# A change to a kernel

A Trainium2 kernel in raw Bass. Each change is traced through the code before it is run; then its result is given, and at the end why.

## The inputs

From the reference program:

~~~python
kernel_name = 'mk_adj_resnorm_d4_adj_128_a78b43'
~~~

The reference program's inputs, by name, type and shape:

~~~text
x: float32 [32, 512, 128]
adj: float32 [512, 512]
L0_gnn_q: float32 [128, 128]
L0_gnn_k: float32 [128, 128]
L0_gnn_v: float32 [128, 128]
L1_gnn_Wi: float32 [128, 128]
L1_gnn_bi: float32 [128]
L1_gnn_We: float32 [256, 1]
L1_gnn_be: float32 [1]
L1_gnn_Wn: float32 [256, 128]
L1_gnn_bn: float32 [128]
L1_gnn_Wm: float32 [256, 128]
L1_gnn_bm: float32 [128]
L2_gnn_weight: float32 [3, 1, 128, 128]
L2_gnn_bias: float32 [1, 1, 128]
L3_gnn_w3_w: float32 [128, 256]
L3_gnn_w3_b: float32 [128]
L3_gnn_u3_w: float32 [128, 128]
L3_gnn_u3_b: float32 [128]
L3_gnn_w4_w: float32 [128, 256]
L3_gnn_w4_b: float32 [128]
L3_gnn_w5_w: float32 [128, 256]
L3_gnn_w5_b: float32 [128]
L3_gnn_u5_w: float32 [128, 128]
L3_gnn_u5_b: float32 [128]
~~~

## The kernel

This version passes the check below. Parts that the changes do not touch are left out, as marked.

~~~python
from contextlib import ExitStack
import concourse.bass as bass
from concourse import mybir
F32 = mybir.dt.float32
F32R = mybir.dt.float32r
ALU = mybir.AluOpType
ACT = mybir.ActivationFunctionType
AX = mybir.AxisListType
P = 128
SLOTS = 4
PAIRS = SLOTS // 2
STEPS = 5
ALPHA = 0.005
# ... lines 14 to 88 left out
def body(engine):
    period = sum(length for _, length in STAGES) + SLOT_LAG
    at = []
    for s in range(SLOTS):
        time = (s // 2) * PAIR_LAG + (s % 2) * SLOT_LAG
        for n, (name, length) in enumerate(STAGES):
            if name == "lap1" and s % 2 == 0 or name == "spread2" and s % 2 == 1:
                time += SLOT_LAG
            if name not in ("lap1", "lap_lo", "lap2") or s % 2:
                t = time + elag(engine, n)
                at.append((t % period, s, n, name, int(t // period)))
            time += length
    assert all(behind in (0, 1) for *_, behind in at)
    order = [(name, s, behind) for _, s, _, name, behind in sorted(at)]
    if engine in TURN_AT:
        k = [(name, s) for name, s, _ in order].index(TURN_AT[engine])
# ... lines 105 to 114 stand in the diff
XT_HIS = len(XT_HI)
GT = {"query": 1, **{f"m{k}": 2 + k for k in range(STEPS)}}
COPIED = {"xv": 1, "w_last": 2, "w": 3, "x3": 4}
NH = {"x3": 1, **{f"h{k}": 2 + k for k in range(STEPS - 1)}}
PRODUCT = {name: n + 1 for n, name in enumerate(
    ["query", "xv", "mix", "xh", "w_last", "w", "tgt", "sums1", "recv", "out1"]
    + [f"{name}{k}" for k in range(STEPS) for name in ("m", "r", "z", "hv")])}
VECTOR = {name: n + 1 for n, name in enumerate(
    ["rsum", "elu_low1", "elu1", "src_bias", "self", "elu_low2", "elu2"]
    + [f"{name}{k}" for k in range(STEPS) for name in ("rh", "update", "h")])}
POOL = {name: n + 1 for n, name in enumerate(
    ["neg_mean0", "var0", "rstd0", "shift0", "bias1", "half_sum1", "edge_sum1", "sum_lo",
# ... lines 127 to 132 stand in the diff
def build(nc, x, adj, q, k, v, Wi, bi, We, be, Wn, bn, Wm, bm, cheb_w, cheb_b,
          w3_w, w3_b, u3_w, u3_b, w4_w, w4_b, w5_w, w5_b, u5_w, u5_b, out):
    B, N, D = x.shape
    TILES = N // P
    ROUNDS = B // SLOTS
    SCORE_SCALE = 1.0 / (float(D) ** 0.5 * 8.0)
    assert D == P and N == TILES * P and B == ROUNDS * SLOTS
    with ExitStack() as ctx:
        def sb(name, shape, dt=F32):
            return ctx.enter_context(nc.sbuf_tensor(name, shape, dt))
        def sem(name):
            return ctx.enter_context(nc.semaphore(name))
# ... lines 145 to 147 left out
        ones = sb("ones", [P, P])
        ones_r = sb("ones_r", [P, P], F32R)
# ... lines 150 to 152 left out
        adjT = sb("adjT", [P, TILES, N])
        adjT_hi = sb("adjT_hi", [P, TILES, N], F32R)
        adjT_lo = sb("adjT_lo", [P, TILES, N], F32R)
        edge_mask = sb("edge_mask", [P, TILES, N])
        degree = sb("degree", [P, TILES])
        dinv = sb("dinv", [P, TILES])
        neg_dinv = sb("neg_dinv", [P, TILES])
        v_sb = sb("v_sb", [P, D])
        qk_hi, qk_lo = sb("qk_hi", [P, D], F32R), sb("qk_lo", [P, D], F32R)
        Wi_hi, Wi_lo = sb("Wi_hi", [P, D], F32R), sb("Wi_lo", [P, D], F32R)
        We_sb = sb("We_sb", [P, 2])
        tgt_rows = sb("tgt_rows", [P, P])
        v_hi, v_lo = sb("v_hi", [P, D], F32R), sb("v_lo", [P, D], F32R)
        Wn1s = sb("Wn1s", [P, DS])
        Wn2 = sb("Wn2", [P, D])
        Wm_sb = sb("Wm_sb", [P, 2, D])
        C_hi, C_lo = sb("C_hi", [P, 3, D], F32R), sb("C_lo", [P, 3, D], F32R)
        G_R, G_ZR, G_HV = range(3)
# ... lines 171 to 177 stand in the diff
        z_bias, r_bias, hv_bias = sb("z_bias", [P, 1]), sb("r_bias", [P, 1]), sb("hv_bias", [P, 1])
        def per_slot(name, shape, dt=F32):
            return [sb(f"{name}{s}", shape, dt) for s in range(SLOTS)]
        xin = per_slot("xin", [P, TILES, D])
        X_pair = [sb(f"X{i}", [P, 2, TILES, D]) for i in range(PAIRS)]
        X = [X_pair[s // 2][:, s % 2] for s in range(SLOTS)]
# ... lines 184 to 187 left out
        E = [E_pair[s // 2][:, s % 2] for s in range(SLOTS)]
# ... lines 189 to 191 left out
        H = per_slot("H", [P, N])
# ... lines 193 to 201 left out
        psA = [ctx.enter_context(nc.psum_tensor(f"psA{s}", [P, N], F32)) for s in range(SLOTS)]
        psB = [ctx.enter_context(nc.psum_tensor(f"psB{s}", [P, N], F32)) for s in range(SLOTS)]
# ... lines 204 to 211 left out
        c_in = stage_c[:, 0:3 * D].rearrange("p (g d) -> p g d", g=3)
        c_sum = stage_c[:, 3 * D:6 * D].rearrange("p (g d) -> p g d", g=3)
        Wi_in = stage_c[:, 6 * D:7 * D]
        Wn_in = stage_c[:, 7 * D:8 * D]
        five = stage_c[:, 10 * D:15 * D].rearrange("p (g d) -> p g d", g=5)
        keep_pair = [E_pair[i][:, :, 0:2, :].rearrange("p o a (t c) -> p o (a t) c", c=2 * D) for i in range(PAIRS)]
        cheb_keep = [keep_pair[s // 2][:, s % 2] for s in range(SLOTS)]
        r_gate = [E[s][:, 0, :] for s in range(SLOTS)]
        z_gate = [E[s][:, 1, :] for s in range(SLOTS)]
        h_new = [E[s][:, 2, :] for s in range(SLOTS)]
        rh = [E[s][:, 3, :] for s in range(SLOTS)]
# ... lines 223 to 229 stand in the diff
        loaded, stored = sems("loaded"), sems("stored")
        turned = sems("turned")
        scores_ready = sems("scores_ready")
# ... lines 233 to 261 left out
        xg = x.rearrange("b (p t) d -> b p t d", t=TILES)
# ... lines 263 to 269 left out
        def _(sp):
            for s in range(SLOTS):
                sp.sem_inc(stored[s], 16)
                sp.sem_inc(residual[s], 1)
# ... lines 274 to 285 stand in the diff
                    if r + 1 < ROUNDS:
                        sp.wait_ge(residual[s], NORMS * r + 2)
                        sp.dma_start(xin[s][:, :, :], xg[(r + 1) * SLOTS + s]).then_inc(loaded[s], 16)
                for s in range(SLOTS):
                    sp.wait_ge(normed[s], NORMS * (r + 1))
                    sp.dma_start(og[r * SLOTS + s], X[s]).then_inc(stored[s], 16)
            for s in range(SLOTS):
                sp.wait_ge(stored[s], 16 * (ROUNDS + 1))
        @block.gpsimd
        def _(pool):
            nc.gpsimd.memset(ident[:, :], 0.0).then_inc(s_ident0, 1)
            nc.gpsimd.memset(ones[:, :], 1.0).then_inc(s_const, 1)
            nc.gpsimd.memset(neg_half[:, :], -0.5).then_inc(s_const, 1)
            nc.gpsimd.memset(eps_cols[:, :], EPS).then_inc(s_const, 1)
            nc.gpsimd.memset(zero_cols[:, :], 0.0).then_inc(s_const, 1)
            for s in range(SLOTS):
                nc.gpsimd.memset(xv[s][:, :, D:DS], 1.0).then_inc(s_const, 1)
            pool.wait_ge(s_ident0, 1)
            nc.gpsimd.affine_select(out=ident[:, :], in_=ident[:, :], compare_op=ALU.not_equal, fill=1.0,
                                    base=0, pattern=[[-1, P]], channel_multiplier=1).then_inc(s_ident, 1)
# ... lines 306 to 317 stand in the diff
                pool.wait_ge(pool_done[s], POOLS * r + POOL["half_sum1"])
                nc.gpsimd.tensor_tensor(S[s][:, 0, :], S[s][:, 0, :], S[s][:, 1, :], ALU.add).then_inc(pool_done[s], 1)
            def norm(s, r, layer):
                pool.wait_ge(var_ready[s], NORMS * r + layer + 1)
                nc.gpsimd.tensor_tensor(neg_mean[s][:, :], zero_cols[:, :], mv[s][:, :, 0], ALU.subtract).then_inc(pool_done[s], 1)
                nc.gpsimd.tensor_tensor(rstd[s][:, :], mv[s][:, :, 1], eps_cols[:, :], ALU.add).then_inc(pool_done[s], 1)
# ... lines 324 to 326 left out
                nc.gpsimd.tensor_tensor(shift[s][:, :], neg_mean[s][:, :], rstd[s][:, :], ALU.mult).then_inc(pool_done[s], 1)
# ... lines 328 to 347 left out
            stages = {"x1": stage_x1, "edges": stage_edges, "sums1": stage_sums1,
# ... lines 349 to 351 left out
            for k in range(STEPS):
                stages[f"m{k}"] = lambda s, r, k=k: stage_m(s, r, k)
                stages[f"v{k}"] = lambda s, r, k=k: stage_v(s, r, k)
            run("gpsimd", stages, 0, first=True)
            for r in range(1, ROUNDS):
                run("gpsimd", stages, r)
# ... lines 358 to 363 stand in the diff
            act.dma_start(bn_sb[:, :], col(bn)).then_inc(s_small, 16)
            for h in range(2):
                act.dma_start(We_sb[:, h:h + 1], We[h * P:(h + 1) * P, :]).then_inc(s_small, 16)
# ... lines 367 to 379 stand in the diff
            def norm(s, r, layer):
                act.wait_ge(pool_done[s], POOLS * r + POOL[f"shift{layer}"])
                for t in range(TILES):
                    last = nc.scalar.activation(X[s][:, t, :], X[s][:, t, :], ACT.Identity,
                                                scale=rstd[s][:, t:t + 1], bias=shift[s][:, t:t + 1])
                last.then_inc(normed[s], 1)
            def stage_x0(s, r):
                turn(s, r, "x0")
            def stage_query(s, r):
                act.wait_ge(product[s], PRODUCTS * r + PRODUCT["query"])
                nc.scalar.copy(gT_hi[s][:, :], psB[s][:, :]).then_inc(gT_hi_ready[s], 1)
                act.wait_ge(product[s], PRODUCTS * r + PRODUCT["xv"])
                nc.scalar.copy(xv[s][:, :, 0:D], psA[s][:, :].rearrange("p (t d) -> p t d", t=TILES)).then_inc(copied[s], 1)
            def scores(s, r, tiles):
                for t in tiles:
                    ps = (psA, psB)[t % 2][s]
                    act.wait_ge(scores_ready[s], TILES * r + t + 1)
                    nc.scalar.activation(E[s][:, t, :], ps[:, :], ACT.Tanh, scale=SCORE_SCALE).then_inc(tanh_done[s], 1)
                for t in tiles:
# ... lines 399 to 404 stand in the diff
            def stage_x1(s, r):
                turn(s, r, "x1")
            def stage_xh(s, r):
                act.wait_ge(product[s], PRODUCTS * r + PRODUCT["xh"])
                nc.scalar.activation(U[s][:, 0:N], psB[s][:, :], ACT.Exp, bias=bi_sb[:, :]).then_inc(exp_done[s], 1)
            def stage_gates(s, r):
                act.wait_ge(product[s], PRODUCTS * r + PRODUCT["w_last"])
                nc.scalar.copy(xw[s][:, TILES - 1, :], psB[s][:, 0:DS]).then_inc(copied[s], 1)
                act.wait_ge(product[s], PRODUCTS * r + PRODUCT["w"])
                nc.scalar.copy(xw[s][:, 0:TILES - 1, :], w_tiles(psA[s])).then_inc(copied[s], 1)
            def stage_edges(s, r):
                act.wait_ge(vector_done[s], VECTORS * r + VECTOR["src_bias"])
                act.wait_ge(product[s], PRODUCTS * r + PRODUCT["tgt"])
                for t in range(TILES):
                    nc.scalar.activation(E[s][:, t, :], psB[s][:, :], ACT.Tanh, scale=0.5,
                                         bias=src_bias[s][:, t:t + 1]).then_inc(gate_done[s], 1)
# ... lines 421 to 423 left out
            def stage_self(s, r):
                act.wait_ge(product[s], PRODUCTS * r + PRODUCT["recv"])
                nc.scalar.activation(U[s][:, 0:N], psA[s][:, :], ACT.Exp, bias=bn_sb[:, :]).then_inc(exp_done[s], 1)
            def stage_x2(s, r):
                turn(s, r, "x2")
            def cheb(s, r, tiles):
                i, o = s // 2, s % 2
                for t in tiles:
                    ps = (psA, psB)[t % 2][s]
                    act.wait_ge(cheb_ready[s], TILES * r + t + 1)
                    nc.scalar.activation(nh_hi[i][:, t, o, :], ps[:, 2 * D:3 * D], ACT.Copy,
# ... lines 435 to 440 stand in the diff
            def stage_lap1(s, r):
                i = s // 2
                act.wait_ge(lap_ready[i], 4 * r + 2)
                for t in range(TILES):
                    act.wait_ge(lap_sum[i], TILES * r + t + 1)
                    nc.scalar.activation(nh_hi[i][:, t, :, :], keep_pair[i][:, :, t, D:2 * D], ACT.Copy,
                                         scale=dinv[:, t:t + 1]).then_inc(lap_hi_ready[i], 1)
            def stage_x3(s, r):
                i, o = s // 2, s % 2
                act.wait_ge(normed[s], NORMS * r + 3)
                nc.scalar.copy(nh_hi[i][:, :, o, :], X[s]).then_inc(nh_hi_ready[s], 1)
                act.wait_ge(turned[s], TURNS * r + TURNED["x3"])
                nc.scalar.copy(xT_hi[s][:, :], psA[s][:, :]).then_inc(xT_hi_ready[s], 1)
                nc.scalar.copy(H[s][:, :], psA[s][:, :]).then_inc(copied[s], 1)
            def stage_m(s, r, k):
# ... lines 456 to 461 stand in the diff
                act.wait_ge(product[s], PRODUCTS * r + PRODUCT[f"z{k}"])
                nc.scalar.activation(z_gate[s], psB[s][:, :], ACT.Tanh, scale=0.5, bias=z_bias[:, :]).then_inc(z_done[s], 1)
                act.wait_ge(z_done[s], STEPS * r + k + 1)
                nc.scalar.activation(kept[s], z_gate[s], ACT.Copy, scale=-0.5, bias=0.5).then_inc(keep_done[s], 1)
            def stage_rh(s, r, k):
                act.wait_ge(product[s], PRODUCTS * r + PRODUCT[f"hv{k}"])
                nc.scalar.activation(h_new[s], psA[s][:, :], ACT.Tanh, bias=hv_bias[:, :]).then_inc(hv_done[s], 1)
            def stage_split(s, r, k):
                act.wait_ge(vector_done[s], VECTORS * r + VECTOR[f"h{k}"])
                nc.scalar.copy(xT_hi[s][:, :], H[s][:, :]).then_inc(xT_hi_ready[s], 1)
# ... lines 472 to 475 left out
            stages = {"x0": stage_x0, "query": stage_query, "scores01": stage_scores01, "scores23": stage_scores23,
# ... lines 477 to 494 left out
        def _(dve):
            steps = [0]
            def link(instruction):
                steps[0] += 1
                instruction.then_inc(dve_step, 1)
                dve.wait_ge(dve_step, steps[0])
            def split_const(hi, lo, src):
                link(nc.vector.tensor_copy(hi, src))
                nc.vector.tensor_tensor(lo, src, hi.bitcast(F32), ALU.subtract)
            dve.wait_ge(s_adj, 16)
# ... lines 505 to 560 stand in the diff
                dve.wait_ge(xT_hi_ready[s], XT_HIS * r + XT_HI[name])
                lo_part(xT_lo[s][:, :], psA[s][:, :], xT_hi[s][:, :]).then_inc(xT_lo_ready[s], 1)
            def spread(s, r, layer):
                dve.wait_ge(residual[s], NORMS * r + layer + 2)
                for t in range(TILES):
                    last = nc.vector.bn_stats(out=stat[s][:, t, :], in_=X[s][:, t, :])
                last.then_inc(stats_ready[s], 1)
                dve.wait_ge(stats_ready[s], NORMS * r + layer + 1)
                dve.sem_inc(aggr_begun, 1)
                for t in range(TILES):
                    last = nc.vector.bn_aggr(out=mv[s][:, t, :], in_=stat[s][:, t, :])
                last.then_inc(var_ready[s], 1)
            def stage_x0(s, r):
                turn(s, r, "x0")
            def stage_query(s, r):
                dve.wait_ge(gT_hi_ready[s], GTS * r + GT["query"])
                lo_part(gT_lo[s][:, :], psB[s][:, :], gT_hi[s][:, :]).then_inc(gT_lo_ready[s], 1)
            def scores(s, r, tiles):
                for t in tiles:
# ... lines 580 to 587 stand in the diff
                for o, ps in enumerate((psA, psB)):
                    last = nc.vector.reciprocal(rsum[s][:, 2 * o:2 * o + 2].unsqueeze(2), mixed(ps[s])[:, :, D:DS])
                last.then_inc(vector_done[s], 1)
                dve.wait_ge(vector_done[s], VECTORS * r + VECTOR["rsum"])
                dve.wait_ge(stored[s], 16 * (r + 1))
                for t in range(TILES):
                    last = nc.vector.scalar_tensor_tensor(out=X[s][:, t, :], in0=mixed((psA, psB)[t // 2][s])[:, t % 2, 0:D],
                                                          scalar=rsum[s][:, t:t + 1], in1=xin[s][:, t, :],
# ... lines 596 to 601 stand in the diff
                nc.vector.tensor_scalar(U[s][:, 0:N], U[s][:, 0:N], 1.0, -1.0, ALU.min, ALU.add).then_inc(vector_done[s], 1)
                dve.wait_ge(vector_done[s], VECTORS * r + VECTOR[f"elu_low{n}"])
                nc.vector.scalar_tensor_tensor(out=dst, in0=ps, scalar=bias, in1=U[s][:, 0:N],
                                               op0=ALU.add, op1=ALU.max).then_inc(vector_done[s], 1)
            def stage_xh(s, r):
                elu(s, r, 1, psB[s][:, :], bi_sb[:, :], H[s][:, :])
            def stage_gates(s, r):
                dve.wait_ge(copied[s], COPIES * r + COPIED["w"])
# ... lines 610 to 621 stand in the diff
                elu(s, r, 2, psA[s][:, :], bn_sb[:, :], U[s][:, 0:N])
            def stage_out1(s, r):
                dve.wait_ge(product[s], PRODUCTS * r + PRODUCT["out1"])
                dve.wait_ge(pool_done[s], POOLS * r + POOL["bias1"])
# ... lines 626 to 632 stand in the diff
                    ps = (psA, psB)[t % 2][s]
                    dve.wait_ge(cheb_kept[s], TILES * r + t + 1)
                    nc.vector.scalar_tensor_tensor(out=nh_lo[i][:, t, o, :], in0=ps[:, 2 * D:3 * D], scalar=dinv[:, t:t + 1],
                                                   in1=nh_hi[i][:, t, o, :].bitcast(F32),
                                                   op0=ALU.mult, op1=ALU.subtract).then_inc(cheb_lo_ready[s], 1)
            def stage_cheb01(s, r):
                cheb(s, r, (0, 1))
            def stage_cheb23(s, r):
                cheb(s, r, (2, 3))
            def half_bank(ps, t):
# ... lines 643 to 648 stand in the diff
                    nc.vector.scalar_tensor_tensor(out=keep, in0=half_bank(psA[2 * i + t // 2], t), scalar=neg_dinv[:, t:t + 1],
                                                   in1=keep, op0=ALU.mult, op1=ALU.add).then_inc(lap_sum[i], 1)
            def stage_lap_lo(s, r):
                i = s // 2
                for t in range(TILES):
                    dve.wait_ge(lap_hi_ready[i], TILES * r + t + 1)
                    nc.vector.scalar_tensor_tensor(out=nh_lo[i][:, t, :, :], in0=keep_pair[i][:, :, t, D:2 * D],
                                                   scalar=dinv[:, t:t + 1], in1=nh_hi[i][:, t, :, :].bitcast(F32),
                                                   op0=ALU.mult, op1=ALU.subtract).then_inc(lap_lo_ready[i], 1)
# ... lines 658 to 702 left out
            stages = {"x0": stage_x0, "query": stage_query, "scores01": stage_scores01, "scores23": stage_scores23,
# ... lines 704 to 719 left out
        def _(pe):
            def transpose_tiles(dst, src):
                for t in range(TILES):
                    last = nc.tensor.transpose(dst[:, t * P:(t + 1) * P], src(t), ident[:, :])
# ... lines 724 to 730 left out
            for g in range(2):
                last = nc.tensor.transpose(psA[0][:, g * D:(g + 1) * D], qk_in[:, g, :], ident[:, :])
            last.then_inc(s_setup_turned, 1)
            pe.wait_ge(s_adj, 16)
            for m in range(TILES):
                transpose_tiles(psB[m], lambda t: adj_in[:, t, m:N:TILES]).then_inc(s_setup_turned, 1)
            pe.wait_ge(s_setup_qkT, 1)
            nc.tensor.matmul(psA[3][:, 0:D], qkT[:, 0, :], qkT[:, 1, :], start=True, stop=True).then_inc(s_setup_qk, 1)
            pe.wait_ge(s_sum, 1)
            for g in range(3):
                nc.tensor.transpose(psA[1][:, g * D:(g + 1) * D], w_sum[:, g, :], ident[:, :])
            pe.wait_ge(s_gru, 16 * 5)
# ... lines 743 to 754 stand in the diff
                        for _ in range(count):
                            nc.tensor.matmul((psA, psB)[bank][owner][:, :], adjT_hi[:, 0, 0:P], adjT_hi[:, 0, :],
                                             start=True, stop=True)
            def stage_x0(s, r):
                pe.wait_ge(loaded[s], 16 * r + 16)
                pe.wait_ge(residual[s], NORMS * r + 1)
                transpose_tiles(psA[s], lambda t: xin[s][:, t, :]).then_inc(turned[s], 1)
            def stage_query(s, r):
                pe.wait_ge(xT_lo_ready[s], XTS * r + XT["x0"])
                three_pass(psB[s][:, :], qk_hi[:, :], qk_lo[:, :], xT_hi[s][:, :], xT_lo[s][:, :]).then_inc(product[s], 1)
                for t in range(TILES):
                    c = slice(t * P, (t + 1) * P)
                    last = three_pass(psA[s][:, t * D:(t + 1) * D], xT_hi[s][:, c], xT_lo[s][:, c], v_hi[:, :], v_lo[:, :])
# ... lines 768 to 781 left out
            def stage_mix(s, r):
                pe.wait_ge(edges_ready[s], 2 * TILES * r + TILES)
                for n in range(TILES):
                    dst = mixed((psA, psB)[n // 2][s])[:, n % 2, :]
                    for t in range(TILES):
                        last = nc.tensor.matmul(dst, E[s][:, t, n * P:(n + 1) * P], xv[s][:, t, :], start=(t == 0), stop=(t == TILES - 1))
                last.then_inc(product[s], 1)
            def stage_x1(s, r):
# ... lines 790 to 798 stand in the diff
                for t in range(TILES - 1):
                    last = nc.tensor.matmul(w_tiles(psA[s])[:, t, :], H[s][:, t * P:(t + 1) * P], Wn1s[:, :], start=True, stop=True)
                last.then_inc(product[s], 1)
            def stage_edges(s, r):
                pe.wait_ge(copied[s], COPIES * r + COPIED["w_last"])
                nc.tensor.matmul(psB[s][:, :], tgt_rows[:, :], H[s][:, :], start=True, stop=True).then_inc(product[s], 1)
# ... lines 805 to 813 left out
            def stage_self(s, r):
                pe.wait_ge(vector_done[s], VECTORS * r + VECTOR["self"])
                nc.tensor.matmul(psA[s][:, :], Wn2[:, :], S[s][:, 1, :], start=False, stop=True).then_inc(product[s], 1)
            def stage_out1(s, r):
                pe.wait_ge(vector_done[s], VECTORS * r + VECTOR["elu2"])
                for t in range(TILES):
                    dst, c = psB[s][:, t * D:(t + 1) * D], slice(t * P, (t + 1) * P)
                    nc.tensor.matmul(dst, U[s][:, c], Wm_sb[:, 0, :], start=True, stop=False)
                    last = nc.tensor.matmul(dst, H[s][:, c], Wm_sb[:, 1, :], start=False, stop=True)
                last.then_inc(product[s], 1)
# ... lines 824 to 829 stand in the diff
                    if t >= 2:
                        pe.wait_ge(cheb_lo_ready[s], TILES * r + t - 1)
# ... lines 832 to 837 stand in the diff
                cheb(s, r, (2, 3))
            def lap(i, ps, exact):
                for t in range(TILES):
                    dst = ps[2 * i + t // 2][:, (t % 2) * 2 * D:(t % 2 + 1) * 2 * D]
                    c = slice(t * P, (t + 1) * P)
                    for m in range(TILES):
                        hi = nh_hi[i][:, m, :, :].rearrange("p o d -> p (o d)")
                        lo = nh_lo[i][:, m, :, :].rearrange("p o d -> p (o d)")
                        nc.tensor.matmul(dst, adjT_hi[:, m, c], hi, start=(m == 0), stop=False)
                        last = nc.tensor.matmul(dst, adjT_hi[:, m, c], lo, start=False, stop=(exact and m == TILES - 1))
                        if not exact:
                            last = nc.tensor.matmul(dst, adjT_lo[:, m, c], hi, start=False, stop=(m == TILES - 1))
# ... lines 850 to 855 stand in the diff
            def stage_lap2(s, r, exact):
                pe.wait_ge(lap_lo_ready[s // 2], TILES * (r + 1))
                lap(s // 2, psB, exact)
            def stage_x3(s, r):
                keep_warm("x3", s)
                pe.wait_ge(normed[s], NORMS * r + 3)
                transpose_tiles(psA[s], lambda t: X[s][:, t, :]).then_inc(turned[s], 1)
            def stage_m(s, r, k, exact):
# ... lines 864 to 867 left out
                for m in range(TILES):
                    hi, lo = nh_hi[i][:, m, o, :], nh_lo[i][:, m, o, :]
                    nc.tensor.matmul(psA[s][:, :], hi, adjT_hi[:, m, :], start=(m == 0), stop=False)
                    last = nc.tensor.matmul(psA[s][:, :], lo, adjT_hi[:, m, :], start=False, stop=(exact and m == TILES - 1))
                    if not exact:
                        last = nc.tensor.matmul(psA[s][:, :], hi, adjT_lo[:, m, :], start=False, stop=(m == TILES - 1))
                last.then_inc(product[s], 1)
            def stage_uh(s, r, k):
                if k > 0:
                    pe.wait_ge(z_done[s], STEPS * r + k)
# ... lines 878 to 883 stand in the diff
                three_pass(psA[s][:, :], Gw_hi[:, G_HV, :], Gw_lo[:, G_HV, :], gT_hi[s][:, :], gT_lo[s][:, :], stop=False)
                pe.wait_ge(r_done[s], STEPS * r + k + 1)
                nc.tensor.matmul(psB[s][:, :], Gw_hi[:, G_ZR, :], gT_hi[s][:, :], start=False, stop=False, skip_group_check=True)
                nc.tensor.matmul(psB[s][:, :], Gw_hi[:, G_ZR, :], gT_lo[s][:, :], start=False, stop=False, skip_group_check=True)
                nc.tensor.matmul(psB[s][:, :], Gw_lo[:, G_ZR, :], gT_hi[s][:, :], start=False, stop=True,
                                 skip_group_check=True).then_inc(product[s], 1)
            def stage_rh(s, r, k):
                pe.wait_ge(vector_done[s], VECTORS * r + VECTOR[f"rh{k}"])
                nc.tensor.matmul(psA[s][:, :], U5[:, :], rh[s], start=False, stop=True).then_inc(product[s], 1)
# ... lines 893 to 899 stand in the diff
                          "cheb01": stage_cheb01, "cheb23": stage_cheb23,
                          "lap1": lambda s, r: stage_lap1(s, r, exact), "lap2": lambda s, r: stage_lap2(s, r, exact), "x3": stage_x3}
                for k in range(STEPS):
                    stages[f"m{k}"] = lambda s, r, k=k: stage_m(s, r, k, exact)
                    stages[f"uh{k}"] = lambda s, r, k=k: stage_uh(s, r, k)
                    stages[f"r{k}"] = lambda s, r, k=k: stage_r(s, r, k)
# ... lines 906 to 915 stand in the diff
                rounds(exact=False)
_INS = ["x", "adj", "L0_gnn_q", "L0_gnn_k", "L0_gnn_v", "L1_gnn_Wi", "L1_gnn_bi", "L1_gnn_We", "L1_gnn_be",
# ... lines 918 to 936 left out
~~~

## The check

Each version is built for the chip and then run in the instruction-level simulator with its race detector on. The run must end, and the outputs must be finite and agree with the reference within bounds. A version can fail by a data race, a semaphore race, a deadlock, NaN or inf, wrong values, a read of memory that it has not written, or a refusal by the build. The simulator fills memory that was never written with NaN and refuses most reads of bytes that still belong to an earlier tile. The race detector takes semaphore waits and drains, with what follows from them, as order. Queue order serves between TensorE's matmuls and transposes, except in the row-tile case below; on another engine it does not order a compute instruction's write after an earlier compute instruction's read, whatever the distance. It also counts as data races, when nothing orders them, two engines on one PSUM bank and 32-partition quadrant, reads included; two matmuls from different row tiles of one tiling mode into one bank and quadrant; and two Pool instructions in which different Q7 cores both read or both write the same 16 partitions, the cores being counted from each operand's start partition. A wait on an engine's compute instruction covers its earlier compute instructions. Most reads of SBUF or PSUM bytes last written under another tensor's name are refused, padding included.

## Change 1, to the kernel above

~~~diff
--- before.py
+++ after.py
@@ -105,10 +105,14 @@
         assert not any(behind for *_, behind in order[k:])
         order = [(name, s, 1) for name, s, _ in order[k:]] + order[:k]
     return order
-def run(engine, stages, r, first=False, last=False):
-    for name, s, behind in body(engine):
-        if name in stages and not (first and behind) and not (last and not behind):
-            stages[name](s, r - behind)
+def run(engine, stages, r, first=False, last=False, part=None):
+    order = [(name, s, behind) for name, s, behind in body(engine)
+             if name in stages and not (first and behind) and not (last and not behind)]
+    if part is not None:
+        cut = ([name for name, _, _ in order] + ["lap1"]).index("lap1")
+        order = order[:cut] if part == 0 else order[cut:]
+    for name, s, behind in order:
+        stages[name](s, r - behind)
 TURNED = {"x0": 1, "x1": 2, "x2": 3, "x3": 4, **{f"h{k}": 5 + k for k in range(STEPS)}}
 XT = {"x0": 1, "x1": 2, "x2": 3}
 XT_HI = {"x0": 1, "x1": 2, "sum": 3, "x2": 4, "x3": 5, **{f"h{k}": 6 + k for k in range(STEPS - 1)}}
@@ -127,6 +131,7 @@
      "neg_mean1", "var1", "rstd1", "shift1", "bias2", "neg_mean2", "var2", "rstd2", "shift2"]
     + [f"{name}{k}" for k in range(STEPS) for name in ("h_lo", "kept")] + ["neg_mean3", "var3", "rstd3", "shift3"])}
 TURNS, XTS, GTS, NHS, COPIES, PRODUCTS, VECTORS, POOLS = map(len, (TURNED, XT, GT, NH, COPIED, PRODUCT, VECTOR, POOL))
+SETUP = {name: n + 1 for n, name in enumerate(["qk", "Wi", "Wn", "Gw", "C", "mask", "adj", "bias"])}
 DS = 129
 NORMS = 4
 WARM = {"x3": [(0, 0, 0, 14)]}
@@ -171,7 +176,7 @@
         Gw_hi, Gw_lo = sb("Gw_hi", [P, 3, D], F32R), sb("Gw_lo", [P, 3, D], F32R)
         U3_hi, U3_lo = sb("U3_hi", [P, D], F32R), sb("U3_lo", [P, D], F32R)
         U5 = sb("u5T", [P, D])
-        flag_cols, flag = sb("flag_cols", [P, 1]), sb("flag", [1, 1], mybir.dt.int32)
+        flag_ends, flag_cols, flag = sb("flag_ends", [P, 2]), sb("flag_cols", [P, 1]), sb("flag", [1, 1], mybir.dt.int32)
         bi_sb, bn_sb, be_sb = sb("bi_sb", [P, 1]), sb("bn_sb", [P, 1]), sb("be_sb", [P, 1])
         bm_rows, cb_rows = sb("bm_rows", [P, D]), sb("cb_rows", [P, D])
         gate_bias = sb("gate_bias", [P, 5])
@@ -223,7 +228,7 @@
         kept = [S[s][:, 1, :] for s in range(SLOTS)]
         s_adj, s_qk, s_gru, s_cheb, s_small = sem("s_adj"), sem("s_qk"), sem("s_gru"), sem("s_cheb"), sem("s_small")
         s_const, s_ident0, s_ident = sem("s_const"), sem("s_ident0"), sem("s_ident")
-        s_mask = sem("s_mask")
+        s_adjT, s_gates = sem("s_adjT"), sem("s_gates")
         s_setup_turned, s_setup_qkT, s_setup_qk = sem("s_setup_turned"), sem("s_setup_qkT"), sem("s_setup_qk")
         s_flag_cols, s_flag_sum, s_flag = sem("s_flag_cols"), sem("s_flag_sum"), sem("s_flag")
         s_sum, s_degree, s_dinv, s_setup, dve_step = sem("s_sum"), sem("s_degree"), sem("s_dinv"), sem("s_setup"), sem("dve_step")
@@ -274,12 +279,13 @@
             sp.dma_start(adj_in[:, :, :], adj.rearrange("(p t) m -> p t m", t=TILES)).then_inc(s_adj, 16)
             sp.dma_start(qk_in[:, 0, :], q).then_inc(s_qk, 16)
             sp.dma_start(qk_in[:, 1, :], k).then_inc(s_qk, 16)
-            for s in range(SLOTS):
-                sp.dma_start(xin[s][:, :, :], xg[s]).then_inc(loaded[s], 16)
+            sp.dma_start(xin[0][:, :, :], xg[0]).then_inc(loaded[0], 16)
             for g, w in enumerate((w3_w, w4_w, w5_w)):
                 sp.dma_start(w_in[:, g, :, :], w.rearrange("p (h d) -> p h d", h=2)).then_inc(s_gru, 16)
             sp.dma_start(u_in[:, 0, :], u3_w).then_inc(s_gru, 16)
             sp.dma_start(u_in[:, 1, :], u5_w).then_inc(s_gru, 16)
+            for s in range(1, SLOTS):
+                sp.dma_start(xin[s][:, :, :], xg[s]).then_inc(loaded[s], 16)
             sp.dma_start(c_in[:, :, :], cheb_w.rearrange("k a c d -> c (k a) d")).then_inc(s_cheb, 16)
             for r in range(ROUNDS):
                 for s in range(SLOTS):
@@ -306,12 +312,7 @@
             pool.wait_ge(s_degree, 1)
             pool.wait_ge(s_const, 4 + SLOTS)
             nc.gpsimd.tensor_tensor(dinv[:, :], degree[:, :], neg_half[:, :], ALU.pow).then_inc(s_dinv, 1)
-            pool.wait_ge(s_flag_cols, 1)
-            nc.gpsimd.tensor_scalar(edge_mask[:, :, :], adjT[:, :, :], 0.0, ALPHA, ALU.is_equal, ALU.mult).then_inc(s_mask, 1)
-            pool.wait_ge(s_mask, 1)
-            nc.gpsimd.tensor_tensor(edge_mask[:, :, :], adjT[:, :, :], edge_mask[:, :, :], ALU.add).then_inc(s_mask, 1)
             pool.wait_ge(s_small, 16 * 15)
-            pool.wait_ge(s_setup, 1)
             def stage_edges(s, r):
                 pool.wait_ge(edges_ready[s], 2 * TILES * (r + 1))
                 nc.gpsimd.tensor_tensor(S[s][:, :, :], E[s][:, 0:2, :], E[s][:, 2:4, :], ALU.add).then_inc(pool_done[s], 1)
@@ -358,6 +359,7 @@
             run("gpsimd", stages, ROUNDS, last=True)
         @block.scalar
         def _(act):
+            act.dma_start(v_sb[:, :], v).then_inc(s_small, 16)
             for g, b in enumerate((w3_b, w4_b, w5_b, u3_b, u5_b)):
                 act.dma_start(gate_bias[:, g:g + 1], col(b)).then_inc(s_small, 16)
             act.dma_start(bi_sb[:, :], col(bi)).then_inc(s_small, 16)
@@ -367,13 +369,20 @@
             act.dma_start(be_sb[:, :], rows(be)).then_inc(s_small, 16)
             act.dma_start(bm_rows[:, :], rows(bm)).then_inc(s_small, 16)
             act.dma_start(cb_rows[:, :], cheb_b.rearrange("a b d -> (a b) d").partition_broadcast(P)).then_inc(s_small, 16)
-            act.dma_start(v_sb[:, :], v).then_inc(s_small, 16)
             act.dma_start(Wm_sb[:, :, :], Wm.rearrange("(h p) d -> p h d", h=2)).then_inc(s_small, 16)
             act.dma_start(Wi_in, Wi).then_inc(s_cheb, 16)
             act.dma_start(Wn_in, Wn[0:P, :]).then_inc(s_cheb, 16)
             act.dma_start(Wn2[:, :], Wn[P:2 * P, :]).then_inc(s_small, 16)
+            for t in range(TILES):
+                act.wait_ge(s_setup_turned, 2 + t)
+                nc.scalar.copy(adjT[:, t, :], psB[t][:, :]).then_inc(s_adjT, 1)
+            act.wait_ge(s_setup_turned, 2 + TILES)
+            nc.scalar.copy(five[:, 3, :], psA[1][:, 0:D]).then_inc(s_gates, 1)
+            nc.scalar.copy(five[:, G_R, :], psA[1][:, D:2 * D]).then_inc(s_gates, 1)
+            nc.scalar.copy(five[:, G_HV, :], psA[1][:, 2 * D:3 * D]).then_inc(s_gates, 1)
+            nc.scalar.copy(five[:, 4, :], psA[2][:, 0:D]).then_inc(s_gates, 1)
+            nc.scalar.activation(U5[:, :], psA[2][:, D:2 * D], ACT.Copy, scale=0.5).then_inc(s_gates, 1)
             act.wait_ge(s_small, 16 * 15)
-            act.wait_ge(s_setup, 1)
             def turn(s, r, name):
                 act.wait_ge(turned[s], TURNS * r + TURNED[name])
                 nc.scalar.copy(xT_hi[s][:, :], psA[s][:, :]).then_inc(xT_hi_ready[s], 1)
@@ -399,6 +408,12 @@
                     act.wait_ge(tanh_done[s], TILES * r + t + 1)
                     nc.scalar.activation(E[s][:, t, :], E[s][:, t, :], ACT.Exp, scale=8.0).then_inc(exp_done[s], 1)
             def stage_scores01(s, r):
+                if r == 0 and s == 0:
+                    act.wait_ge(s_degree, 1)
+                if r == 0 and s == 1:
+                    act.wait_ge(s_setup, SETUP["qk"])
+                if r == 0 and s == 2:
+                    act.wait_ge(s_setup, SETUP["C"])
                 scores(s, r, (0, 1))
             def stage_scores23(s, r):
                 scores(s, r, (2, 3))
@@ -435,6 +450,8 @@
                                          scale=dinv[:, t:t + 1])
                     nc.scalar.copy(cheb_keep[s][:, t, :], ps[:, 0:2 * D]).then_inc(cheb_kept[s], 1)
             def stage_cheb01(s, r):
+                if r == 0:
+                    act.wait_ge(s_dinv, 1)
                 cheb(s, r, (0, 1))
             def stage_cheb23(s, r):
                 cheb(s, r, (2, 3))
@@ -456,6 +473,8 @@
                 act.wait_ge(product[s], PRODUCTS * r + PRODUCT[f"m{k}"])
                 nc.scalar.copy(gT_hi[s][:, :], psA[s][:, :]).then_inc(gT_hi_ready[s], 1)
             def stage_r(s, r, k):
+                if r == 0 and k == 0:
+                    act.wait_ge(s_setup, SETUP["bias"])
                 act.wait_ge(product[s], PRODUCTS * r + PRODUCT[f"r{k}"])
                 nc.scalar.activation(r_gate[s], psB[s][:, :], ACT.Tanh, scale=0.5, bias=r_bias[:, :]).then_inc(r_done[s], 1)
             def stage_v(s, r, k):
@@ -505,56 +524,60 @@
             nc.vector.tensor_reduce(degree[:, :], adj_in, AX.X, ALU.add).then_inc(s_degree, 1)
             dve.wait_ge(s_setup_turned, 1)
             nc.vector.tensor_copy(qkT, psA[0][:, 0:2 * D].rearrange("p (g d) -> p g d", g=2)).then_inc(s_setup_qkT, 1)
-            for t in range(TILES):
-                dve.wait_ge(s_setup_turned, 2 + t)
-                last = nc.vector.tensor_copy(adjT[:, t, :], psB[t][:, :])
-            link(last)
-            link(nc.vector.tensor_copy(adjT_hi[:, :, :], adjT[:, :, :]))
-            link(nc.vector.tensor_tensor(adjT_lo[:, :, :], adjT[:, :, :], adjT_hi[:, :, :].bitcast(F32), ALU.subtract))
-            link(nc.vector.tensor_scalar(edge_mask[:, :, :], adjT_lo[:, :, :].bitcast(F32), 0.0, None, ALU.not_equal))
-            nc.vector.tensor_reduce(flag_cols[:, :], edge_mask[:, :, :], AX.XY, ALU.max).then_inc(s_flag_cols, 1)
-            dve.wait_ge(s_flag_cols, 1)
+            dve.wait_ge(s_setup_qk, 1)
+            link(nc.vector.tensor_copy(qk_hi[:, :], psA[3][:, 0:D]))
+            nc.vector.tensor_tensor(qk_lo[:, :], psA[3][:, 0:D], qk_hi[:, :].bitcast(F32), ALU.subtract)
             dve.wait_ge(s_gru, 16 * 5)
             nc.vector.tensor_tensor(w_sum, w_in[:, :, 0, :], w_in[:, :, 1, :], ALU.add).then_inc(s_sum, 1)
-            dve.wait_ge(s_setup_turned, 2 + TILES)
-            nc.vector.tensor_copy(five[:, 3, :], psA[1][:, 0:D])
-            nc.vector.tensor_copy(five[:, G_R, :], psA[1][:, D:2 * D])
-            link(nc.vector.tensor_copy(five[:, G_HV, :], psA[1][:, 2 * D:3 * D]))
-            nc.vector.tensor_copy(five[:, 4, :], psA[2][:, 0:D])
-            nc.vector.tensor_scalar(U5[:, :], psA[2][:, D:2 * D], 0.5, None, ALU.mult)
-            link(nc.vector.tensor_tensor(five[:, G_ZR, :], five[:, 3, :], five[:, G_R, :], ALU.subtract))
-            split_const(Gw_hi[:, :, :], Gw_lo[:, :, :], five[:, 0:3, :])
-            split_const(U3_hi[:, :], U3_lo[:, :], five[:, 4, :])
-            dve.wait_ge(s_cheb, 16 * 3)
-            nc.vector.tensor_tensor(c_sum[:, 0, :], c_in[:, 0, :], c_in[:, 1, :], ALU.add)
-            nc.vector.scalar_tensor_tensor(out=c_sum[:, 1, :], in0=c_in[:, 2, :], scalar=4.0, in1=c_in[:, 1, :],
-                                           op0=ALU.mult, op1=ALU.add)
-            link(nc.vector.tensor_scalar(c_sum[:, 2, :], c_in[:, 2, :], 2.0, None, ALU.mult))
-            link(nc.vector.tensor_tensor(c_sum[:, 0, :], c_sum[:, 0, :], c_in[:, 2, :], ALU.add))
-            split_const(C_hi[:, :, :], C_lo[:, :, :], c_sum)
-            split_const(Wi_hi[:, :], Wi_lo[:, :], Wi_in)
-            nc.vector.tensor_scalar(Wn1s[:, 0:D], Wn_in, 0.5, None, ALU.mult)
             dve.wait_ge(s_small, 16 * 15)
-            nc.vector.tensor_copy(Wn1s[:, D:DS], We_sb[:, 0:1])
-            split_const(v_hi[:, :], v_lo[:, :], v_sb[:, :])
-            dve.wait_ge(s_const, 4 + SLOTS)
-            nc.vector.tensor_scalar(Wn2[:, :], Wn2[:, :], 0.5, None, ALU.mult)
-            nc.vector.tensor_copy(ones_r[:, :], ones[:, :])
-            nc.vector.tensor_scalar(tgt_rows[:, :], ones[:, :], We_sb[:, 1:2], None, ALU.mult)
-            nc.vector.tensor_tensor(hv_bias[:, :], gate_bias[:, 2:3], gate_bias[:, 4:5], ALU.add)
-            nc.vector.tensor_tensor(z_bias[:, :], gate_bias[:, 0:1], gate_bias[:, 3:4], ALU.add)
-            link(nc.vector.tensor_tensor(r_bias[:, :], gate_bias[:, 1:2], gate_bias[:, 3:4], ALU.add))
-            nc.vector.tensor_scalar(z_bias[:, :], z_bias[:, :], 0.5, None, ALU.mult)
-            nc.vector.tensor_scalar(r_bias[:, :], r_bias[:, :], 0.5, None, ALU.mult)
-            dve.wait_ge(s_dinv, 1)
-            nc.vector.tensor_scalar(neg_dinv[:, :], dinv[:, :], -1.0, None, ALU.mult)
-            dve.wait_ge(s_flag_sum, 1)
-            nc.vector.tensor_copy(flag[:, :], psA[3][0:1, D:D + 1]).then_inc(s_flag, 1)
-            dve.wait_ge(s_setup_qk, 1)
-            link(nc.vector.tensor_copy(five[:, 0, :], psA[3][:, 0:D]))
-            link(nc.vector.tensor_copy(qk_hi[:, :], five[:, 0, :]))
-            nc.vector.tensor_tensor(qk_lo[:, :], five[:, 0, :], qk_hi[:, :].bitcast(F32), ALU.subtract).then_inc(s_setup, 1)
-            dve.wait_ge(s_setup, 1)
+            link(nc.vector.tensor_copy(v_hi[:, :], v_sb[:, :]))
+            nc.vector.tensor_tensor(v_lo[:, :], v_sb[:, :], v_hi[:, :].bitcast(F32), ALU.subtract).then_inc(s_setup, 1)
+            def setup_Wi():
+                dve.wait_ge(s_cheb, 16 * 3)
+                link(nc.vector.tensor_copy(Wi_hi[:, :], Wi_in))
+                nc.vector.tensor_tensor(Wi_lo[:, :], Wi_in, Wi_hi[:, :].bitcast(F32), ALU.subtract).then_inc(s_setup, 1)
+            def setup_Wn():
+                nc.vector.tensor_scalar(Wn1s[:, 0:D], Wn_in, 0.5, None, ALU.mult)
+                nc.vector.tensor_copy(Wn1s[:, D:DS], We_sb[:, 0:1])
+                dve.wait_ge(s_const, 4 + SLOTS)
+                nc.vector.tensor_scalar(Wn2[:, :], Wn2[:, :], 0.5, None, ALU.mult)
+                nc.vector.tensor_copy(ones_r[:, :], ones[:, :])
+                nc.vector.tensor_scalar(tgt_rows[:, :], ones[:, :], We_sb[:, 1:2], None, ALU.mult).then_inc(s_setup, 1)
+            def setup_Gw():
+                dve.wait_ge(s_gates, 5)
+                link(nc.vector.tensor_tensor(five[:, G_ZR, :], five[:, 3, :], five[:, G_R, :], ALU.subtract))
+                split_const(Gw_hi[:, :, :], Gw_lo[:, :, :], five[:, 0:3, :])
+                link(nc.vector.tensor_copy(U3_hi[:, :], five[:, 4, :]))
+                nc.vector.tensor_tensor(U3_lo[:, :], five[:, 4, :], U3_hi[:, :].bitcast(F32), ALU.subtract).then_inc(s_setup, 1)
+            def setup_C():
+                nc.vector.tensor_tensor(c_sum[:, 0, :], c_in[:, 0, :], c_in[:, 1, :], ALU.add)
+                nc.vector.scalar_tensor_tensor(out=c_sum[:, 1, :], in0=c_in[:, 2, :], scalar=4.0, in1=c_in[:, 1, :],
+                                               op0=ALU.mult, op1=ALU.add)
+                link(nc.vector.tensor_scalar(c_sum[:, 2, :], c_in[:, 2, :], 2.0, None, ALU.mult))
+                link(nc.vector.tensor_tensor(c_sum[:, 0, :], c_sum[:, 0, :], c_in[:, 2, :], ALU.add))
+                link(nc.vector.tensor_copy(C_hi[:, :, :], c_sum))
+                nc.vector.tensor_tensor(C_lo[:, :, :], c_sum, C_hi[:, :, :].bitcast(F32), ALU.subtract).then_inc(s_setup, 1)
+            def setup_mask():
+                dve.wait_ge(s_adjT, TILES)
+                link(nc.vector.tensor_scalar(edge_mask[:, :, :], adjT[:, :, :], 0.0, ALPHA, ALU.is_equal, ALU.mult))
+                nc.vector.tensor_tensor(edge_mask[:, :, :], adjT[:, :, :], edge_mask[:, :, :], ALU.add).then_inc(s_setup, 1)
+            def setup_adj():
+                link(nc.vector.tensor_copy(adjT_hi[:, :, :], adjT[:, :, :]))
+                nc.vector.tensor_tensor(adjT_lo[:, :, :], adjT[:, :, :], adjT_hi[:, :, :].bitcast(F32),
+                                        ALU.subtract).then_inc(s_setup, 1)
+                dve.wait_ge(s_setup, SETUP["adj"])
+                nc.vector.tensor_reduce(flag_ends[:, 0:1], adjT_lo[:, :, :].bitcast(F32), AX.XY, ALU.max)
+                link(nc.vector.tensor_reduce(flag_ends[:, 1:2], adjT_lo[:, :, :].bitcast(F32), AX.XY, ALU.min))
+                link(nc.vector.tensor_scalar(flag_ends[:, :], flag_ends[:, :], 0.0, None, ALU.not_equal))
+                nc.vector.tensor_reduce(flag_cols[:, :], flag_ends[:, :], AX.X, ALU.max).then_inc(s_flag_cols, 1)
+            def setup_bias():
+                nc.vector.tensor_tensor(hv_bias[:, :], gate_bias[:, 2:3], gate_bias[:, 4:5], ALU.add)
+                nc.vector.tensor_tensor(z_bias[:, :], gate_bias[:, 0:1], gate_bias[:, 3:4], ALU.add)
+                link(nc.vector.tensor_tensor(r_bias[:, :], gate_bias[:, 1:2], gate_bias[:, 3:4], ALU.add))
+                nc.vector.tensor_scalar(z_bias[:, :], z_bias[:, :], 0.5, None, ALU.mult)
+                nc.vector.tensor_scalar(r_bias[:, :], r_bias[:, :], 0.5, None, ALU.mult)
+                dve.wait_ge(s_dinv, 1)
+                nc.vector.tensor_scalar(neg_dinv[:, :], dinv[:, :], -1.0, None, ALU.mult).then_inc(s_setup, 1)
             def lo_part(lo, src, hi):
                 return nc.vector.tensor_tensor(lo, src, hi.bitcast(F32), ALU.subtract)
             def turn(s, r, name):
@@ -580,8 +603,16 @@
                     dve.wait_ge(exp_done[s], (TILES + 2) * r + t + 1)
                     nc.vector.tensor_tensor(E[s][:, t, :], E[s][:, t, :], adjT[:, t, :], ALU.mult).then_inc(edges_ready[s], 1)
             def stage_scores01(s, r):
+                if r == 0 and s == 0:
+                    dve.wait_ge(s_adjT, TILES)
+                    setup_Wi()
+                    setup_Wn()
+                if r == 0 and s == 1:
+                    setup_Gw()
                 scores(s, r, (0, 1))
             def stage_scores23(s, r):
+                if r == 0 and s == 0:
+                    setup_C()
                 scores(s, r, (2, 3))
             def stage_sums0(s, r):
                 dve.wait_ge(product[s], PRODUCTS * r + PRODUCT["mix"])
@@ -596,6 +627,8 @@
                                                           op0=ALU.mult, op1=ALU.add)
                 last.then_inc(residual[s], 1)
             def stage_x1(s, r):
+                if r == 0 and s == 0:
+                    setup_mask()
                 turn(s, r, "x1")
             def elu(s, r, n, ps, bias, dst):
                 dve.wait_ge(exp_done[s], (TILES + 2) * r + TILES + n)
@@ -610,12 +643,15 @@
                 nc.vector.tensor_scalar(src_bias[s][:, :].unsqueeze(2), xw[s][:, :, D:DS], be_sb[:, :], 0.5,
                                         ALU.add, ALU.mult).then_inc(vector_done[s], 1)
             def stage_edges(s, r):
-                dve.wait_ge(s_mask, 2)
+                if r == 0:
+                    dve.wait_ge(s_setup, SETUP["mask"])
                 for t in range(TILES):
                     dve.wait_ge(gate_done[s], TILES * r + t + 1)
                     nc.vector.scalar_tensor_tensor(out=E[s][:, t, :], in0=E[s][:, t, :], scalar=1.0, in1=edge_mask[:, t, :],
                                                    op0=ALU.add, op1=ALU.mult).then_inc(edges_ready[s], 1)
             def stage_sums1(s, r):
+                if r == 0 and s == 0:
+                    setup_adj()
                 dve.wait_ge(product[s], PRODUCTS * r + PRODUCT["sums1"])
                 nc.vector.tensor_tensor(S[s][:, 1, :], psB[s][:, :], H[s][:, :], ALU.mult).then_inc(vector_done[s], 1)
             def stage_self(s, r):
@@ -626,7 +662,12 @@
                 nc.vector.tensor_tensor(X[s], psB[s][:, :].rearrange("p (t d) -> p t d", t=TILES), X[s],
                                         ALU.add).then_inc(residual[s], 1)
             def stage_x2(s, r):
+                if r == 0 and s == 0:
+                    setup_bias()
                 turn(s, r, "x2")
+                if r == 0 and s == 0:
+                    dve.wait_ge(s_flag_sum, 1)
+                    nc.vector.tensor_copy(flag[:, :], psB[s][0:1, 0:1]).then_inc(s_flag, 1)
             def cheb(s, r, tiles):
                 i, o = s // 2, s % 2
                 for t in tiles:
@@ -643,6 +684,8 @@
                 return ps[:, (t % 2) * 2 * D:(t % 2 + 1) * 2 * D].rearrange("p (o d) -> p o d", o=2)
             def stage_lap1(s, r):
                 i = s // 2
+                if r == 0:
+                    dve.wait_ge(s_setup, SETUP["bias"])
                 for t in range(TILES):
                     dve.wait_ge(lap_ready[i], 4 * r + t // 2 + 1)
                     keep = keep_pair[i][:, :, t, D:2 * D]
@@ -743,12 +786,11 @@
             for g in range(2):
                 last = nc.tensor.transpose(psA[2][:, g * D:(g + 1) * D], u_in[:, g, :], ident[:, :])
             last.then_inc(s_setup_turned, 1)
-            pe.wait_ge(s_flag_cols, 1)
-            nc.tensor.matmul(psA[3][0:1, D:D + 1], flag_cols[:, :], ones[:, 0:1], start=True, stop=True).then_inc(s_flag_sum, 1)
             pe.wait_ge(s_small, 16 * 15)
-            pe.wait_ge(s_setup, 1)
-            pe.wait_ge(s_flag, 1)
-            inexact = pe.value_load(flag[0:1, 0:1])
+            pe.wait_ge(s_const, 4 + SLOTS)
+            pe.wait_ge(s_adjT, TILES)
+            pe.wait_ge(s_gates, 5)
+            pe.wait_ge(s_setup, SETUP["qk"])
             def keep_warm(name, s):
                 for slot, bank, owner, count in WARM.get(name, ()):
                     if slot == s:
@@ -790,9 +832,13 @@
                 pe.wait_ge(normed[s], NORMS * r + 1)
                 transpose_tiles(psA[s], lambda t: X[s][:, t, :]).then_inc(turned[s], 1)
             def stage_xh(s, r):
+                if r == 0:
+                    pe.wait_ge(s_setup, SETUP["Wi"])
                 pe.wait_ge(xT_lo_ready[s], XTS * r + XT["x1"])
                 three_pass(psB[s][:, :], Wi_hi[:, :], Wi_lo[:, :], xT_hi[s][:, :], xT_lo[s][:, :]).then_inc(product[s], 1)
             def stage_gates(s, r):
+                if r == 0:
+                    pe.wait_ge(s_setup, SETUP["Wn"])
                 pe.wait_ge(vector_done[s], VECTORS * r + VECTOR["elu1"])
                 t = TILES - 1
                 nc.tensor.matmul(psB[s][:, 0:DS], H[s][:, t * P:(t + 1) * P], Wn1s[:, :], start=True, stop=True).then_inc(product[s], 1)
@@ -824,6 +870,9 @@
             def stage_x2(s, r):
                 pe.wait_ge(normed[s], NORMS * r + 2)
                 transpose_tiles(psA[s], lambda t: X[s][:, t, :]).then_inc(turned[s], 1)
+                if r == 0 and s == 0:
+                    pe.wait_ge(s_flag_cols, 1)
+                    nc.tensor.matmul(psB[s][0:1, 0:1], flag_cols[:, :], ones[:, 0:1], start=True, stop=True).then_inc(s_flag_sum, 1)
             def cheb(s, r, tiles):
                 for t in tiles:
                     c = slice(t * P, (t + 1) * P)
@@ -832,6 +881,10 @@
                     three_pass((psA, psB)[t % 2][s][:, 0:3 * D], xT_hi[s][:, c], xT_lo[s][:, c],
                                C_hi[:, :, :].rearrange("p g d -> p (g d)"), C_lo[:, :, :].rearrange("p g d -> p (g d)")).then_inc(cheb_ready[s], 1)
             def stage_cheb01(s, r):
+                if r == 0 and s == 0:
+                    pe.wait_ge(s_flag, 1)
+                if r == 0:
+                    pe.wait_ge(s_setup, SETUP["C"])
                 pe.wait_ge(xT_lo_ready[s], XTS * r + XT["x2"])
                 cheb(s, r, (0, 1))
             def stage_cheb23(s, r):
@@ -850,6 +903,8 @@
                     if t % 2:
                         last.then_inc(lap_ready[i], 1)
             def stage_lap1(s, r, exact):
+                if r == 0:
+                    pe.wait_ge(s_setup, SETUP["adj"])
                 pe.wait_ge(cheb_lo_ready[s - 1], TILES * (r + 1))
                 pe.wait_ge(cheb_lo_ready[s], TILES * (r + 1))
                 lap(s // 2, psA, exact)
@@ -878,6 +933,8 @@
                 pe.wait_ge(pool_done[s], POOLS * r + POOL[f"h_lo{k}"])
                 three_pass(psB[s][:, :], U3_hi[:, :], U3_lo[:, :], xT_hi[s][:, :], xT_lo[s][:, :], stop=False)
             def stage_r(s, r, k):
+                if r == 0 and k == 0:
+                    pe.wait_ge(s_setup, SETUP["Gw"])
                 pe.wait_ge(gT_lo_ready[s], GTS * r + GT[f"m{k}"])
                 three_pass(psB[s][:, :], Gw_hi[:, G_R, :], Gw_lo[:, G_R, :], gT_hi[s][:, :], gT_lo[s][:, :], start=False).then_inc(product[s], 1)
             def stage_v(s, r, k):
@@ -893,7 +950,7 @@
             def stage_t(s, r, k):
                 pe.wait_ge(vector_done[s], VECTORS * r + VECTOR[f"h{k}"])
                 transpose_tiles(psA[s], lambda t: H[s][:, t * P:(t + 1) * P]).then_inc(turned[s], 1)
-            def rounds(exact):
+            def all_stages(exact):
                 stages = {"x0": stage_x0, "query": stage_query, "scores01": stage_scores01, "scores23": stage_scores23,
                           "mix": stage_mix, "x1": stage_x1, "xh": stage_xh, "gates": stage_gates,
                           "edges": stage_edges, "agg": stage_agg, "sums1": stage_sums1, "self": stage_self, "out1": stage_out1, "x2": stage_x2,
@@ -906,10 +963,16 @@
                     stages[f"rh{k}"] = lambda s, r, k=k: stage_rh(s, r, k)
                     stages[f"v{k}"] = lambda s, r, k=k: stage_v(s, r, k)
                     stages[f"t{k}"] = lambda s, r, k=k: stage_t(s, r, k)
-                run("tensor", stages, 0, first=True)
+                return stages
+            def rounds(exact):
+                stages = all_stages(exact)
+                run("tensor", stages, 0, first=True, part=1)
                 for r in range(1, ROUNDS):
                     run("tensor", stages, r)
                 run("tensor", stages, ROUNDS, last=True)
+            run("tensor", all_stages(True), 0, first=True, part=0)
+            pe.wait_ge(s_flag, 1)
+            inexact = pe.value_load(flag[0:1, 0:1])
             with pe.If(inexact == 0):
                 rounds(exact=True)
             with pe.Else():
~~~

### Trace

1. Hunks in order.
 - `run` gains `part`, cutting at the first `lap1`.
 - `SETUP` numbers s_setup from 1 to 8.
 - `flag_ends` [P,2] is new. s_mask is replaced by s_adjT and s_gates.
 - SP loads xin[1..3] later.
 - Pool loses the edge_mask work and its s_setup wait.
 - ACT issues the v DMA first and copies psB[t] to adjT and psA[1], psA[2] to `five` and U5. It waits on s_degree, s_setup and s_dinv inside stages.
 - DVE splits its setup into functions called in slot 0 and slot 1 stages. The flag copy moves to x2.
 - PE moves the flag matmul to psB[0][0:1,0:1], adds round 0 waits, and loads the flag after part 0.

2. Do the s_setup_turned counts fit ACT? The qk transposes give 1. The four adj groups into psB[0..3] give 2, 3, 4, 5. The psA[1] transposes have no increment, and the psA[2] pair gives 6. ACT waits 2+t, so 2..5, then 2+4=6, which covers the earlier psA[1] transposes. While ACT reads psB[t], PE writes later psB banks or psA[1], psA[2], psA[3], all other banks. Before the stages PE waits `s_adjT, TILES` and `s_gates, 5`, so those banks are free on reuse.

3. The psA[3] path: DVE waits s_setup_qk, links qk_hi, and subtracts for qk_lo. PE has no other setup write to psA[3], and its stages follow `pe.wait_ge(s_setup, SETUP["qk"])`. That is value 1, incremented by v_lo, behind qk_lo on DVE. Can PE and DVE lock here? PE issues the qk matmul before waiting s_sum, and DVE has qkT finished before waiting s_setup_qk. No cycle. v_sb lands under s_small: 5 gate biases, bi, bn, We twice, be, bm, cb, v, Wm and Wn2 make 15, matching 16*15.

4. The DVE order of s_setup increments is v_lo 1, Wi 2 and Wn 3 (scores01 slot 0), Gw 4 (scores01 slot 1), C 5 (scores23 slot 0), mask 6 (x1 slot 0), adj 7 (sums1 slot 0), bias 8 (x2 slot 0). The stage lengths are left out, so whether scores01 slot 1 precedes scores23 slot 0 cannot be read. If those two swapped, would a PE wait break? PE reads C_hi and later U3_hi, Gw_hi after `SETUP["C"]`=5, by which both have incremented. That swap is harmless there and for ACT slot 2. All increments come from one engine in order.

5. Same-engine hazards inside the new functions, one at a time.
 - setup_Gw: ACT's five writes arrive by s_gates. five[1] is linked before split_const, which links hi before lo. U3_hi is linked.
 - setup_C: the link on c_sum[2] covers c_sum[0] and c_sum[1]. The add is linked, and C_hi is linked.
 - setup_mask: the first write is linked before the in-place add.
 - setup_adj: adjT_hi is linked. adjT_lo increments to 7 and is waited on. The link on the min reduction covers the max reduction, and the not_equal is linked before the last reduction.
 - setup_bias: the link on r_bias covers z_bias.
 - setup_Wn has disjoint writes and one in-place instruction.

 neg_dinv is read in DVE lap1 after waiting for 8.

6. Removed waits: who now covers each constant? ACT uses dinv after `act.wait_ge(s_dinv, 1)` in cheb01. r_bias is used after 8, and z_bias and hv_bias follow later in its queue. bi_sb and bn_sb come under s_small. U5 is covered for PE by s_gates. Wi_hi has wait 2. Wn1s, tgt_rows, ones_r and Wn2 have wait 3, taken in gates before edges and self. uh0 reads U3_hi with no wait of its own; `SETUP["C"]` in cheb01 covers it. adjT_hi and adjT_lo are covered by 7 in lap1. DVE reads adjT after `dve.wait_ge(s_adjT, TILES)`. DVE's lo half of cheb reads dinv after setup_bias waited s_dinv. The Pool stages printed read pool-made or s_small data; lines 328 to 347 are left out.

7. Staging memory: the placement of adj_in, qk_in, w_in and stage_c stands in lines 204 to 211, left out. The waits suggest E[0], E[1], E[2]. For slot 0, ACT waits s_degree (DVE's read) and already has the adj transposes through turned 6. For slot 1, s_setup 1 follows the w_in read and s_setup_qk, and turned 6 covers u_in and w_sum in PE. For slot 2, value 5 follows the reads of c_in, c_sum, Wi_in, Wn_in and `five`. DVE's own later writes to E follow exp_done, hence those waits. ACT writes `five` at 10D to 15D while DMA writes 0 to 3D and 6D to 8D, with no overlap.

8. The flag: DVE in sums1 slot 0 raises s_flag_cols. PE x2 slot 0 first waits normed 2, which follows the DVE out1 read of psB[0]. It then transposes into psA[0], and the matmul writes psB[0][0,0] with start=True. DVE turns psA[0], waits s_flag_sum, and reads psB[0][0:1,0:1] into flag. Could cheb t=1 write psB[0] meanwhile? `pe.wait_ge(s_flag, 1)` precedes cheb01 slot 0. ACT reads only psA[0] in x2, so there is no bank conflict. Per the Trainium skill on PSUM, a start matmul clears bits of the bank's quadrant; the next cheb product on this bank is a fresh three_pass, so no sum is lost. The flag is nonzero exactly where the max or min of adjT_lo is nonzero.

9. Deadlock from the flag? PE cheb01 slot 0 already needs DVE's xT_lo from x2 slot 0, and the flag copy is two instructions later, dependent on a PE matmul already issued. setup_bias waits s_dinv, whose Pool inputs are s_degree and s_const, both early. ACT slot 2 waits value 5, produced at the head of DVE scores23 slot 0 before that stage waits for anything. This locks if DVE scores01 of slot 2 comes before scores23 of slot 0; the values are unseen.

10. The split of run: with first=True the behind entries vanish, and the remaining order rises in time for each slot. Part 0 ends before the first lap1, so lap2 and m, which use `exact`, lie after it for the first pair, and later still for the second. Part 1 takes the identical list from the cut. Nothing is skipped or doubled, and `flag` is written before value_load.

11. Operands: ScalarE reads PSUM and writes fp32 SBUF. DVE reads one PSUM operand each time. Pool touches no PSUM. flag_ends adds 8 bytes of data per partition; the total cannot be formed. The xin reordering only delays slots 1..3, each with its own loaded semaphore.

12. Weighing: no fault on the printed lines. The riskiest new access is the flag matmul on psB[0] amid slot 0 work, closed by `pe.wait_ge(normed[s], NORMS * r + 2)` before and `pe.wait_ge(s_flag, 1)` after. The remaining risk is the unseen stage order and staging placement. The forecast is a pass.

Verdict before the run: it passes the check (chance of passing: 82 in 100).

### Result

The version passed the check. It also gave the right result on a Trainium2 chip.

## Why change 1 passed

A near version read memory that it had not written, or went out of bounds:

~~~text
RuntimeError: Attempt to read data for sbuf tensor flag (id: 40) accessed memory that's uninitialized
~~~

From that version to this one:

~~~diff
--- before.py
+++ after.py
@@ -972,4 +972,5 @@
                 run("tensor", stages, ROUNDS, last=True)
             run("tensor", all_stages(True), 0, first=True, part=0)
+            pe.wait_ge(s_flag, 1)
             inexact = pe.value_load(flag[0:1, 0:1])
             with pe.If(inexact == 0):
~~~

The riskiest access is the load of the exactness flag, now made after part 0 of the rounds: `inexact = pe.value_load(flag[0:1, 0:1])`. VectorE writes `flag` only in its x2 stage of slot 0, after the ones matmul into `psB[s][0:1, 0:1]`, and marks it with `.then_inc(s_flag, 1)`. The line that keeps the load right is the `pe.wait_ge(s_flag, 1)` directly in front of it.

The near version lacks only that wait, and its run stopped on the read of `flag` as uninitialized. So the load ran before VectorE's copy, although `stage_cheb01` holds another `pe.wait_ge(s_flag, 1)`. That one did not protect the load.

Why not is only likely. The first-trip order on TensorE, cut and turned by `TURN_AT`, has no cheb01 of slot 0 before the load. The deciding `TURN_AT` entry is not printed.

The rule, from the code and the message: the register load needs, ahead of it in TensorE's queue, a wait that covers the flag's producer. The matmul feeding the flag comes earlier on TensorE, in x2 of slot 0, so the wait can be met.

The trace in hindsight. The forecast was right. Step 8 decided most of it: it followed flag_cols, the matmul on psB[0] and the copy to `flag`, and recounting finds the order sound. One sentence of step 6 is false: the printed Pool stages do not read only pool-made or s_small data, since `stage_edges` reads E and `norm` reads `mv`, both written by VectorE and covered by the waits on `edges_ready` and `var_ready`; the verdict does not hang on it. Step 10 said "`flag` is written before value_load" without quoting the wait that closes it, and step 12 ranked the psB[0] matmul as riskiest, not the load, so the real guard was touched but not tested. Steps 4, 7 and 9 rested on left-out stage lengths and memory placement; the pass settles for the simulator that these order and place well enough, and the chip run gave the right result. The s_small count of 15 and the s_setup_turned count of 6 recount correctly.

To carry over. When a register load that steers a branch is moved behind other work, check that a wait on its producer comes before it on its engine; do not count on a wait inside a stage of the same queue unless that stage is known to come before the load.
